# A change to a kernel

A Trainium2 kernel in raw Bass. Each change is traced through the code before it is run; then its result is given, and at the end why.

## The kernel

This version passes the check below. Parts that the changes do not touch are left out, as marked.

~~~python
from contextlib import ExitStack
import concourse.bass as bass
from concourse import mybir
from concourse.alu_op_type import AluOpType as ALU
F32 = mybir.dt.float32
F32R = mybir.dt.float32r
ACT = mybir.ActivationFunctionType
AX = mybir.AxisListType
P = 128
NB = 8
ROWS = 256
COLS = 512
BANK = 512
EPS = 1e-5
KEY_MASKED = -3.0e38
# ... lines 16 to 21 stand in the diff
def wait(eng, count, b, k, back=0):
# ... lines 23 to 28 stand in the diff
        run(b, False, False)
    run(NB, False, True)
def raw(ap):
    return ap.bitcast(F32)
# ... lines 33 to 36 left out
def attention_stage(nc, name, x_in, x_out, kv_in, weights, cols, ident_dram, *, head_dim, queries,
                    keys, halves=1, norm=False, self_kv=False, kv_also_q=False, key_mask=None,
                    fixed_mask=None, score_mask=None, channel_out=False, v_row=None, out_row=None,
                    norm_out=False, res_in=None):
    cols_dram, at_col, n_cols = cols
    NG = weights["o"].shape[0] // P
    CH = NG * P
    OW = weights["o"].shape[1]
    G = P // head_dim
    H = NG * G
    NI = queries // P
    NJ = keys // P
    II = BANK // keys
    SPG = NI // II
    QW = II * P
    UPG = SPG * G
    U = UPG * NG
    S = SPG * NG
# ... lines 55 to 57 left out
    VN = min(CH, BANK)
    NV = NJ * (CH // VN)
    KX = 4 if norm else 2
    KC = 0 if self_kv else kv_in.shape[1] // P
    scale = float(head_dim) ** -0.5
    from_x = [("x", k) for k in range(KX)]
    from_c = [("c", k) for k in range(KC)]
# ... lines 65 to 119 stand in the diff
            return ctx.enter_context(nc.sbuf_tensor(f"{name}_{what}", shape, dt))
        def pair(what, shape):
            return sb(what + "_high", shape, F32R), sb(what + "_low", shape, F32R)
        sems = []
        def sem(what):
            sems.append(nc.alloc_semaphore(f"{name}_{what}"))
            return sems[-1]
        def count(what, per):
            return Count(sem(what), per)
# ... lines 129 to 134 left out
        res = sb("res", [P, 2, COLS])
        if norm:
# ... lines 137 to 139 left out
            stats = sb("stats", [P, 2, 6])
            mean_var = sb("mean_var", [P, 2, 2])
            std = sb("std", [P, 2])
            rstd = sb("rstd", [P, 2])
        else:
            x2 = pair("x", [P, 2, COLS])
        if not self_kv:
            c_raw = sb("c_raw", [P, KC, keys])
            c2 = pair("c", [P, KC, keys])
        q_flat = sb("q_flat", [P, queries])
        q_part = sb("q_part", [P, queries], F32R)
# ... lines 151 to 159 stand in the diff
        inv_cols = sb("inv_cols", [P, QW])
        mixed32 = sb("mixed32", [P, 2, QW])
        mixed2 = pair("mixed", [P, NG, queries])
        y_sb = sb("y", [P, 2, COLS])
# ... lines 164 to 169 left out
        if key_mask is not None:
            mask_next = sb("mask_next", [P, keys], key_mask.dtype)
            mask_add = sb("mask_add", [P, 1, keys])
        elif masked:
            mask_mul = sb("mask_mul", [P, II, keys])
            mask_add = sb("mask_add", [P, II, keys])
# ... lines 176 to 189 stand in the diff
        ps_score = [ps(f"score{i}", [P, BANK]) for i in range(2)]
        ps_turn = [ps(f"turn{i}", [P, BANK]) for i in range(2)]
        ps_mix = [ps(f"mix{i}", [P, 2, BANK // 2]) for i in range(2)]
        w_loaded = [sem(f"weights_loaded{i}") for i in range(STAGING)]
        consts_in, x_loaded, c_loaded = sem("consts_in"), sem("x_loaded"), sem("c_loaded")
        res_loaded, mask_loaded = sem("res_loaded"), sem("mask_loaded")
        stored, setup = sem("stored"), sem("setup")
        passed_dve, passed_pool, passed_sp = sem("passed_dve"), sem("passed_pool"), sem("passed_sp")
        w_high, w_low = sem("weights_high"), sem("weights_low")
        in_ready = count("projected", len(in_items))
        scored, turned_ready, mix_ready = count("scored", U), count("turned", U), count("mixed", S + 2)
        stat_ready = count("stat_ready", 2)
        in_act, in_dve = count("in_taken_act", NG), count("in_taken_dve", len(in_dve_items))
        kept_act, kept_dve = count("turned_kept_act", U // 2), count("turned_kept_dve", U // 2)
        mix_taken, stat_taken = count("mix_taken", S + 2), count("stat_taken", 2)
        exped, maxed, inv_ready = count("exped", U), count("maxed", U), count("inverted", S)
        k_high, q_padded = count("k_high", NG), count("q_padded", NG)
# ... lines 207 to 212 left out
        sq_ready, std_n_ready, normed_out = count("squares", 1), count("std_n", 1), count("normed_out", 1)
        dve_chain = count("dve_chain", (2 if norm else 0) + 2 * S + (1 if norm_out else 0)
                          + (0 if not masked else U if key_mask is not None else 2 * U))
        pool_chain = count("pool_chain", 2 * NG + (1 if key_mask is not None else 0))
        n_setup = 2 + (1 if norm_out else 0) + (1 if HPT > 1 else 0) + (1 if fixed_mask is not None else 0)
        n_consts = 3 + (v_row is not None) + (out_row is not None) + (fixed_mask is not None)
        y_done, y_signals = (normed_out, 1) if norm_out else (mix_taken, S + 2)
        x_src = x_in.rearrange("b (k p) l -> b p k l", p=P)
        r_src = (x_in if res_in is None else res_in).rearrange("b (k p) l -> b p k l", p=P)
        y_dst = x_out.rearrange("b (k p) l -> b p k l", p=P)
# ... lines 223 to 229 stand in the diff
        for g in range(NG):
# ... lines 231 to 236 stand in the diff
                    yield x, kind, i, back
        with nc.Block() as block:
            @block.sync
            def _(sp):
                sp.dma_start(x_raw[:, :, :], x_src[0]).then_inc(x_loaded, 16)
                if not self_kv:
                    sp.dma_start(c_raw[:, :, :], c_src[0]).then_inc(c_loaded, 16)
                sp.dma_start(head_mask[:, :], weights["head_mask"]).then_inc(consts_in, 16)
                sp.dma_start(col[:, :], cols_dram).then_inc(consts_in, 16)
                sp.dma_start(ident[:, :], ident_dram).then_inc(consts_in, 16)
                if v_row is not None:
                    sp.dma_start(v_bias[:, :], v_row.partition_broadcast(P)).then_inc(consts_in, 16)
                if out_row is not None:
# ... lines 250 to 267 stand in the diff
                    else:
                        wait(sp, x_low, b, 0)
                    sp.dma_start(x_raw[:, :, :], x_src[b]).then_inc(x_loaded, 16)
                    if not self_kv:
                        wait(sp, c_low, b, 0)
                        sp.dma_start(c_raw[:, :, :], c_src[b]).then_inc(c_loaded, 16)
                    if key_mask is not None or score_mask is not None:
                        wait(sp, mask_ready, b, 0)
                        sp.sem_inc(passed_sp, 1)
                        mask_load(b)
                    wait(sp, y_done, b, y_signals, back=1)
                    sp.dma_start(y_dst[b - 1], y_sb[:, :, :]).then_inc(stored, 16)
                    sp.dma_start(res[:, :, :], r_src[b]).then_inc(res_loaded, 16)
                wait(sp, y_done, NB, y_signals, back=1)
                sp.dma_start(y_dst[NB - 1], y_sb[:, :, :]).then_inc(stored, 16)
                sp.wait_ge(stored, 16 * NB + 16)
            @block.gpsimd
            def _(pool):
                nc.gpsimd.memset(eps_col[:, :], EPS).then_inc(setup, 1)
# ... lines 287 to 291 left out
                nc.gpsimd.tensor_scalar(q_bias[:, :], col[:, at_col["q"]:at_col["q"] + NG], scale, 1.0,
                                        ALU.mult, ALU.mult).then_inc(setup, 1)
# ... lines 294 to 310 stand in the diff
                            for h in range(G):
                                nc.gpsimd.tensor_scalar(q2[0][:, i % 2, h, :], flat, head_mask[:, h:h + 1], 1.0,
                                                        ALU.mult, ALU.mult)
                            linked(nc.gpsimd.tensor_tensor(q_part[:, :], flat, raw(q_part[:, :]), ALU.subtract))
                            for h in range(G):
                                ins = nc.gpsimd.tensor_scalar(q2[1][:, i % 2, h, :], raw(q_part[:, :]),
                                                              head_mask[:, h:h + 1], 1.0, ALU.mult, ALU.mult)
                            ins.then_inc(q_padded.sem, 1)
                        elif kind == "mask" and (key_mask is not None or score_mask is not None):
                            pool.wait_ge(mask_loaded, 16 * b + 16)
                            wait(pool, maxed, b, 0)
                            pool.sem_inc(passed_pool, 1)
                            if key_mask is not None:
                                linked(nc.gpsimd.tensor_copy(mask_add[:, 0, :], mask_next[:, :]))
                                nc.gpsimd.tensor_scalar(mask_add[:, 0, :], mask_add[:, 0, :], -KEY_MASKED,
                                                        KEY_MASKED, ALU.mult, ALU.add).then_inc(mask_ready.sem, 1)
                            else:
                                nc.gpsimd.tensor_scalar(mask_mul[:, :, :], mask_next[:, :, :], 1.0, 1.0,
                                                        ALU.mult, ALU.mult)
                                nc.gpsimd.tensor_scalar(mask_add[:, :, :], mask_next[:, :, :], 10000.0, -10000.0,
                                                        ALU.mult, ALU.add).then_inc(mask_ready.sem, 1)
                        elif kind == "res" and out_row is not None:
                            pool.wait_ge(res_loaded, 16 * b + 16)
                            pool.sem_inc(passed_pool, 1)
# ... lines 335 to 358 stand in the diff
                        elif kind == "xsplit":
                            wait(act, in_dve, b, in_dve_items.index(("turnx", i)) + 1)
                            wait(act, in_ready, b, 0)
# ... lines 362 to 391 stand in the diff
                            g, st = divmod(i, SPG)
                            wait(act, mix_taken, b, i + 1, back)
                            nc.scalar.activation(mixed2[0][:, g, st * QW:(st + 1) * QW], mixed32[:, i % 2, :],
                                                 ACT.Copy).then_inc(mixed_high.sem, 1)
                        elif kind == "stat" and i == 0:
# ... lines 397 to 426 stand in the diff
                            wait(dve, high, b, 1)
                            nc.vector.tensor_tensor(dst[1][:, :, :], src[:, :, :], raw(dst[0][:, :, :]), ALU.subtract
                                                    ).then_inc(low.sem, 1)
                        elif kind == "stats":
# ... lines 431 to 443 stand in the diff
                            ins.then_inc(xn_ready.sem, 1)
                        elif kind == "turnx":
                            wait(dve, in_ready, b, in_items.index((kind, i)) + 1)
# ... lines 447 to 452 left out
                        elif kind == "xsplit":
                            wait(dve, x_high, b, i + 1)
                            nc.vector.tensor_tensor(x2[1][:, 2 * i:2 * i + 2, :], xt32[:, 2 * i:2 * i + 2, :],
# ... lines 456 to 462 stand in the diff
                                                           ALU.subtract).then_inc(in_dve.sem, 1)
# ... lines 464 to 470 stand in the diff
                                dst = v_sb[:, j, :].rearrange("p (t e w) -> p t e w", e=HPT, w=TW)
                                sv = src.rearrange("p (t e w) -> p t e w", e=HPT, w=wide)
# ... lines 473 to 477 left out
                            else:
                                ins = nc.vector.tensor_copy(v_sb[:, j, o * VN:(o + 1) * VN], src)
                            ins.then_inc(in_dve.sem, 1)
                        elif kind == "score":
# ... lines 482 to 524 stand in the diff
                        elif kind == "keep":
                            g, st = divmod(i, SPG)
                            at = slice(st * QW, (st + 1) * QW)
                            wait(dve, mixed_high, b, i + 1, back)
                            nc.vector.tensor_tensor(mixed2[1][:, g, at], mixed32[:, i % 2, :],
                                                    raw(mixed2[0][:, g, at]), ALU.subtract).then_inc(mixed_low.sem, 1)
                        elif kind == "out":
                            wait(dve, mix_ready, b, S + i + 1, back)
                            ps_out = ps_mix[i % 2][:, :, :].rearrange("p a n -> p (a n)")
                            if i == 0:
                                if out_row is not None:
                                    wait(dve, res_ready, b, 1, back)
                                else:
                                    dve.wait_ge(res_loaded, b * 16)
                                dve.wait_ge(stored, b * 16)
# ... lines 540 to 547 left out
                        elif kind == "stat" and i == 0:
                            wait(dve, stat_ready, b, 1, back)
                            for t in range(2):
                                ins = nc.vector.tensor_tensor(res[:, t, :], res[:, t, :], ps_in[bank_of[x]][:, :],
                                                              ALU.subtract)
# ... lines 553 to 565 stand in the diff
                iterations(dve, run)
            @block.tensor
            def _(pe):
                pe.wait_ge(consts_in, 16 * n_consts)
                pe.wait_ge(setup, n_setup)
                def bank_free(x, b, first, last):
# ... lines 572 to 579 left out
                    elif kind == "q":
                        wait(pe, in_act, b, i + 1, back)
# ... lines 582 to 586 left out
                def run(b, first, last):
                    seen = set()
                    def have(kinds):
                        for kind, _ in kinds:
                            if kind not in seen:
                                seen.add(kind)
                                wait(pe, x_low if kind == "x" else c_low, b, NXS if kind == "x" else 1)
                    def weights_split(which):
                        if first and which not in seen:
                            seen.add(which)
                            pe.wait_ge(w_low, pieces_through(which))
                    for x, kind, i, back in steps(first, last):
# ... lines 599 to 601 left out
                        if kind == "turnx":
# ... lines 603 to 605 left out
                                    a = (k % 2) * ROWS + t * P
                                    ins = nc.tensor.transpose(bank[:, a:a + P], xn[:, t, k * P:(k + 1) * P], ident[:, :])
# ... lines 608 to 615 stand in the diff
                                for m, s in enumerate(srcs):
                                    wb = h * len(srcs) + m
# ... lines 618 to 621 left out
                            ins.then_inc(in_ready.sem, 1)
                        elif kind == "v":
# ... lines 624 to 632 left out
                            ins.then_inc(in_ready.sem, 1)
                        elif kind == "score":
                            g, r = divmod(i, UPG)
                            st, h = divmod(r, G)
# ... lines 637 to 643 stand in the diff
                                              [part[:, g % 2, h, a:a + P] for part in q2],
                                              [part[:, g % 2, :] for part in k2], True, True)
                            ins.then_inc(scored.sem, 1)
                        elif kind == "turn":
                            wait(pe, exped, b, i + 1, back)
                            wait(pe, kept_act if i % 2 == 0 else kept_dve, b, i // 2, back)
                            for t in range(II):
# ... lines 651 to 657 stand in the diff
                            g, st = divmod(i, SPG)
                            wait(pe, inv_ready, b, i + 1, back)
                            wait(pe, mix_taken, b, i - 1, back)
                            wait(pe, kept_act, b, (i + 1) * G // 2, back)
                            wait(pe, kept_dve, b, (i + 1) * G // 2, back)
                            if i == 0:
                                wait(pe, in_dve, b, in_dve_items.index(("v", NV - 1)) + 1, back)
# ... lines 665 to 691 left out
                        elif kind == "stat" and i < 2:
# ... lines 693 to 696 left out
                            src = res if i == 0 else sq
# ... lines 698 to 708 left out
def mlp_stage(nc, name, x_in, x_out, w_up, w_down, out_row, cols, ident_dram):
# ... lines 710 to 713 left out
    plan, banks = [], []
# ... lines 715 to 723 left out
    NP = len(banks)
    act_items = [p for p in range(NP) if banks[p] == "act"]
    dve_items = [p for p in range(NP) if banks[p] == "dve"]
    with ExitStack() as ctx:
        def sb(what, shape, dt=F32):
            return ctx.enter_context(nc.sbuf_tensor(f"{name}_{what}", shape, dt))
        sems = []
        def sem(what):
            sems.append(nc.alloc_semaphore(f"{name}_{what}"))
# ... lines 733 to 739 left out
        res = sb("res", [P, 2, COLS])
# ... lines 741 to 743 left out
        y_sb = sb("y", [P, 2, COLS])
        stats = sb("stats", [P, 2, 6])
        mean_var = sb("mean_var", [P, 2, 2])
        std = sb("std", [P, 2])
        rstd = sb("rstd", [P, 2])
# ... lines 749 to 753 left out
        res_loaded = sem("res_loaded")
        stored = sem("stored")
# ... lines 756 to 758 left out
        chain = sem("dve_chain")
# ... lines 760 to 768 left out
        with nc.Block() as block:
# ... lines 770 to 858 left out
            def _(pe):
# ... lines 860 to 862 left out
                with pe.Fori(0, NB) as b:
                    for kind, i, p in plan:
                        q = p - NBANK
                        items, c = (act_items, took_act) if banks[q % NP] == "act" else (dve_items, took_dve)
# ... lines 867 to 938 left out
def layout(i):
# ... lines 940 to 944 left out
    def turned(m):
# ... lines 946 to 988 left out
~~~

## The check

Each version is built for the chip and then run in the instruction-level simulator with its race detector on. The run must end, and the outputs must be finite and agree with the reference within bounds. A version can fail by a data race, a semaphore race, a deadlock, NaN or inf, wrong values, a read of memory that it has not written, or a refusal by the build. The simulator fills memory that was never written with NaN and refuses most reads of bytes that still belong to an earlier tile.

## Change 1, to the kernel above

~~~diff
--- before.py
+++ after.py
@@ -16,6 +16,8 @@
 LOWEST = -3.4e38
 TURN_LAG = 2
 MIX_LAG = 4
+SLOTS = 4
+STAT_AT = (7, 9, 11, 13)
 class Count:
     def __init__(self, sem, per):
         self.sem, self.per = sem, per
@@ -23,6 +25,10 @@
     value = b * count.per + (k - back * count.per)
     if not (isinstance(value, int) and value <= 0):
         eng.wait_ge(count.sem, value)
+def chain_value(b, count, done, chained):
+    if "first" not in chained:
+        return done
+    return b * count.per + (done + chained["first"] - count.per)
 def iterations(eng, run):
     run(0, True, False)
     with eng.Fori(1, NB) as b:
@@ -65,55 +71,61 @@
     q_from = from_x + (from_c if kv_also_q else [])
     kv_from = q_from if (self_kv or kv_also_q) else from_c
     masked = key_mask is not None or fixed_mask is not None or score_mask is not None
+    BACK = UPG if UPG > 2 * MIX_LAG - 1 else 2 * UPG
+    first_back = U - BACK
+    aside = {}
+    def put(p, *items):
+        aside.setdefault(p, []).extend(items)
+    if norm:
+        put(-BACK, ("stats", 0))
+        put(-BACK + 1, ("root", 0))
+        if not self_kv:
+            put(-BACK + 2, ("split", "c"))
+        put(-BACK + 2, ("norm", 0))
+        put(-BACK + 3, ("turnx", 0), ("turnx", 1))
+        put(-BACK + 4, ("xsplit", 0), ("xsplit", 1))
+        put(-BACK + 5, ("q", 0))
+    else:
+        q_at = -max(2 * G, 5)
+        put(q_at - 3, ("split", "x"))
+        put(q_at - 2, ("split", "c"))
+        put(q_at, ("q", 0))
+    put(-2, ("k", 0))
+    for i in range(NV):
+        put(MIX_LAG - 1 + i * G // NV, ("v", i))
+    put(first_back - 1, ("res", 0))
     plan = []
-    fill = {}
-    if self_kv or kv_also_q:
-        fill = {0: [("stats", 0)] if norm else [("split", "x"), ("split", "c")],
-                1: [("norm", 0), ("turnx", 0), ("turnx", 1), ("xsplit", 0), ("xsplit", 1)] if norm else [],
-                3: [("q", 0)]}
-    else:
-        fill = {0: [("split", "c")] + ([("stats", 0)] if norm else [("split", "x")]),
-                1: [("norm", 0)] if norm else [],
-                2: [("turnx", 0), ("turnx", 1), ("xsplit", 0), ("xsplit", 1)] if norm else [],
-                3: [("q", 0)]}
-    first = U - UPG
-    for j in range(UPG + MIX_LAG + 2):
-        if j < UPG:
-            plan.append(("score", first + j, 1))
-        plan += [(kind, i, 0) for kind, i in fill.get(j, [])]
-        if j - TURN_LAG < UPG:
-            plan.append(("turn", first + j - TURN_LAG, 1))
-        if j == UPG:
+    for p in range(-BACK, first_back):
+        def at_unit(kind, x, per=1):
+            total = U // per
+            return (kind, x % total, 1 if x < 0 else 0)
+        n = p % U
+        g, r = divmod(n, UPG)
+        if r == 0 and g + 1 < NG:
+            plan.append(("q", g + 1, int(p < 0)))
+        if p == 0:
             plan.append(("mask", 0, 0))
-            plan.append(("k", 0, 0))
-        m = first + j - MIX_LAG
-        if m < U and m % G == G - 1:
-            plan.append(("mix", m // G, 1))
-        if m <= U and m % G == 0:
-            plan.append(("keep", m // G - 1, 1))
-    plan += [("v", i, 0) for i in range(NV)]
-    plan += [("out", 0, 1), ("out", 1, 1), ("res", 0, 0)]
-    for n in range(first):
-        g, r = divmod(n, UPG)
-        if r == 0:
-            plan.append(("q", g + 1, 0))
-        plan.append(("score", n, 0))
-        if r == 0:
-            plan.append(("k", g + 1, 0))
-        if n >= TURN_LAG:
-            plan.append(("turn", n - TURN_LAG, 0))
-        if norm_out and n in (1, 4, 7):
-            plan.append(("stat", (1, 4, 7).index(n), 1))
-        m = n - MIX_LAG
-        if m >= 0 and m % G == G - 1:
-            plan.append(("mix", m // G, 0))
-        if m > 0 and m % G == 0:
-            plan.append(("keep", m // G - 1, 0))
+        plan.append(at_unit("score", p))
+        if r == 0 and g + 1 < NG:
+            plan.append(("k", g + 1, int(p < 0)))
+        before = [item for item in aside.get(p, []) if item[0] != "v"]
+        plan += [(kind, i, 0) for kind, i in before]
+        plan.append(at_unit("turn", p - TURN_LAG))
+        m = p - MIX_LAG
+        if m % G == 0:
+            plan.append(at_unit("keep", m // G - 1, G))
+        if p in (MIX_LAG, MIX_LAG + max(1, G // 2)):
+            plan.append(("out", int(p > MIX_LAG), 1))
+        if m % G == G - 1:
+            plan.append(at_unit("mix", m // G, G))
+        plan += [(kind, i, 0) for kind, i in aside.get(p, []) if kind == "v"]
+        if norm_out and p in STAT_AT:
+            plan.append(("stat", STAT_AT.index(p), 1))
     bank_users = [x for x, (kind, i, _) in enumerate(plan)
                   if kind in ("q", "k", "v", "turnx") or (kind == "stat" and i < 2)]
     assert len(bank_users) % 2 == 0
     bank_of = {x: n % 2 for n, x in enumerate(bank_users)}
-    in_items = [plan[x][:2] for x in bank_users if plan[x][0] != "stat"]
+    in_items = [plan[x][:2] for back in (0, 1) for x in bank_users if plan[x][0] != "stat" and plan[x][2] == back]
     in_dve_items = [it for it in in_items if it[0] != "q"]
     with ExitStack() as ctx:
         def sb(what, shape, dt=F32):
@@ -151,9 +163,9 @@
         q2 = pair("q", [P, 2, G, queries])
         k2 = pair("k", [P, 2, keys])
         v_sb = sb("v", [P, NJ, H * TW if HPT > 1 else CH])
-        probs = sb("probs", [P, 3, BANK])
+        probs = sb("probs", [P, SLOTS, BANK])
         turned = sb("turned", [P, 2, G, BANK])
-        neg_max = sb("neg_max", [P, 4, II])
+        neg_max = sb("neg_max", [P, SLOTS, II])
         row_sum = sb("row_sum", [P, 2, II, G])
         inv_sum = sb("inv_sum", [P, 2, II, G])
         inv_wide = sb("inv_wide", [P, 2, II, P])
@@ -176,14 +188,15 @@
             if score_mask is not None:
                 mask_next = sb("mask_next", [P, II, keys])
         if masked:
-            s_masked = sb("s_masked", [P, 3, BANK])
-            row_max = sb("row_max", [P, 4, II])
+            s_masked = sb("s_masked", [P, SLOTS, BANK])
+            row_max = sb("row_max", [P, SLOTS, II])
         if norm_out:
             ones = sb("ones", [P, P])
             sq = y_sb
-            std_n = sb("std_n", [P, COLS])
-        STAGING = 4
-        stage_of = turned[:, :, :, :].rearrange("p a g n -> p (a g) n")
+            rstd_n = y_sb[:, 1, :]
+        staging = ([turned[:, a, g, :] for a in range(2) for g in range(2)] + [probs[:, a, :] for a in range(2)]
+                   + [y_sb[:, a, :] for a in range(2)])
+        STAGING = len(staging)
         def ps(what, shape):
             return ctx.enter_context(nc.psum_tensor(f"{name}_{what}", shape, F32))
         ps_in = [ps(f"in{i}", [P, BANK]) for i in range(2)]
@@ -223,7 +236,7 @@
         if not self_kv:
             c_src = kv_in.rearrange("b (k p) l -> b p k l", p=P)
         pieces = []
-        for which, n_from in (("k", len(kv_from)), ("q", len(q_from)), ("v", len(kv_from))):
+        for which, n_from in (("q", len(q_from)), ("k", len(kv_from)), ("v", len(kv_from))):
             for h in range(halves):
                 for i in range(n_from):
                     pieces.append((which, h * n_from + i, weights[which][h][i]))
@@ -231,6 +244,8 @@
             pieces.append(("o", g, weights["o"][g * P:(g + 1) * P, :]))
         def pieces_through(which):
             return max(n for n, (kind, _, _) in enumerate(pieces) if kind == which) + 1
+        def sets_mixed(k):
+            return k if k > 0 else k - 2
         def steps(first, last):
             for x, (kind, i, back) in enumerate(plan):
                 if not (first and back) and not (last and not back):
@@ -250,18 +265,19 @@
                     sp.dma_start(o_bias[:, :], out_row.partition_broadcast(P)).then_inc(consts_in, 16)
                 if fixed_mask is not None:
                     sp.dma_start(mask_mul[:, :, :], fixed_mask).then_inc(consts_in, 16)
-                for n, (which, block_i, src) in enumerate(pieces):
-                    if n >= STAGING:
-                        sp.wait_ge(w_low, n - STAGING + 1)
-                    sp.dma_start(stage_of[:, n % STAGING, 0:src.shape[1]], src).then_inc(w_loaded[n % STAGING], 16)
-                sp.sem_inc(stored, 16)
                 def mask_load(b):
                     if key_mask is not None:
                         sp.dma_start(mask_next[:, :], key_mask[b].partition_broadcast(P)).then_inc(mask_loaded, 16)
                     elif score_mask is not None:
                         sp.dma_start(mask_next[:, :, :], score_mask(b)).then_inc(mask_loaded, 16)
-                mask_load(0)
-                sp.dma_start(res[:, :, :], r_src[0]).then_inc(res_loaded, 16)
+                for n, (which, block_i, src) in enumerate(pieces):
+                    if n == pieces_through("k"):
+                        mask_load(0)
+                        sp.dma_start(res[:, :, :], r_src[0]).then_inc(res_loaded, 16)
+                    if n >= STAGING:
+                        sp.wait_ge(w_low, n - STAGING + 1)
+                    sp.dma_start(staging[n % STAGING][:, 0:src.shape[1]], src).then_inc(w_loaded[n % STAGING], 16)
+                sp.sem_inc(stored, 16)
                 with sp.Fori(1, NB) as b:
                     if norm:
                         wait(sp, xn_ready, b, 0)
@@ -294,17 +310,18 @@
                 if fixed_mask is not None:
                     nc.gpsimd.tensor_scalar(mask_add[:, :, :], mask_mul[:, :, :], 10000.0, -10000.0,
                                             ALU.mult, ALU.add).then_inc(setup, 1)
+                chained = {}
                 def run(b, first, last):
-                    link = [0]
+                    done = [0]
                     def linked(ins):
-                        link[0] += 1
+                        done[0] += 1
                         ins.then_inc(pool_chain.sem, 1)
-                        wait(pool, pool_chain, b, link[0])
+                        pool.wait_ge(pool_chain.sem, chain_value(b, pool_chain, done[0], chained))
                         pool.sem_inc(passed_pool, 1)
                     for _, kind, i, back in steps(first, last):
                         if kind == "q":
-                            wait(pool, in_act, b, i + 1)
-                            wait(pool, scored, b, (i - 1) * UPG)
+                            wait(pool, in_act, b, i + 1, back)
+                            wait(pool, scored, b, (i - 1) * UPG, back)
                             pool.sem_inc(passed_pool, 1)
                             flat = q_flat[:, :]
                             linked(nc.gpsimd.tensor_scalar(q_part[:, :], flat, 1.0, 1.0, ALU.mult, ALU.mult))
@@ -335,24 +352,32 @@
                             for t in range(2):
                                 ins = nc.gpsimd.tensor_tensor(res[:, t, :], res[:, t, :], o_bias[:, :], ALU.add)
                             ins.then_inc(res_ready.sem, 1)
+                    if first:
+                        chained["first"] = done[0]
                 iterations(pool, run)
             @block.scalar
             def _(act):
-                for n, (which, i, src) in enumerate(pieces):
-                    act.wait_ge(w_loaded[n % STAGING], 16 * (n // STAGING + 1))
-                    nc.scalar.activation(w[which][0][:, i, :], stage_of[:, n % STAGING, 0:src.shape[1]], ACT.Copy
-                                         ).then_inc(w_high, 1)
+                split_until = [0]
+                def split_weights(which):
+                    for n in range(split_until[0], pieces_through(which)):
+                        kind, i, src = pieces[n]
+                        act.wait_ge(w_loaded[n % STAGING], 16 * (n // STAGING + 1))
+                        nc.scalar.activation(w[kind][0][:, i, :], staging[n % STAGING][:, 0:src.shape[1]], ACT.Copy
+                                             ).then_inc(w_high, 1)
+                        split_until[0] = n + 1
                 act.wait_ge(consts_in, 16 * n_consts)
                 act.wait_ge(setup, n_setup)
                 def run(b, first, last):
                     for x, kind, i, back in steps(first, last):
+                        if first and kind in ("q", "k", "score"):
+                            split_weights("o" if kind == "score" else kind)
                         if kind == "split":
                             src, dst, loaded, high = ((x_raw, x2, x_loaded, x_high) if i == "x"
                                                       else (c_raw, c2, c_loaded, c_high))
                             act.wait_ge(loaded, 16 * b + 16)
                             wait(act, in_ready, b, 0)
                             nc.scalar.activation(dst[0][:, :, :], src[:, :, :], ACT.Copy).then_inc(high.sem, 1)
-                        elif kind == "norm":
+                        elif kind == "root":
                             wait(act, mv_ready, b, 1)
                             nc.scalar.activation(std[:, :], mean_var[:, :, 1], ACT.Sqrt, bias=eps_col[:, 0:1]
                                                  ).then_inc(std_ready.sem, 1)
@@ -362,30 +387,29 @@
                             nc.scalar.activation(x2[0][:, 2 * i:2 * i + 2, :], xt32[:, 2 * i:2 * i + 2, :], ACT.Copy
                                                  ).then_inc(x_high.sem, 1)
                         elif kind == "q":
-                            wait(act, in_ready, b, in_items.index((kind, i)) + 1)
-                            wait(act, q_padded, b, i)
+                            wait(act, in_ready, b, in_items.index((kind, i)) + 1, back)
+                            wait(act, q_padded, b, i, back)
                             nc.scalar.activation(q_flat[:, :], ps_in[bank_of[x]][:, 0:queries], ACT.Identity,
                                                  bias=q_bias[:, i:i + 1], scale=scale).then_inc(in_act.sem, 1)
                         elif kind == "k":
-                            wait(act, in_ready, b, in_items.index((kind, i)) + 1)
-                            wait(act, scored, b, (i - 1) * UPG)
+                            wait(act, in_ready, b, in_items.index((kind, i)) + 1, back)
+                            wait(act, scored, b, (i - 1) * UPG, back)
                             c = at_col["k"] + i
                             nc.scalar.activation(k2[0][:, i % 2, :], ps_in[bank_of[x]][:, 0:keys], ACT.Identity,
                                                  bias=col[:, c:c + 1]).then_inc(k_high.sem, 1)
                         elif kind == "score":
                             wait(act, maxed, b, i + 1, back)
-                            wait(act, turned_ready, b, i - 2, back)
+                            wait(act, turned_ready, b, i + 1 - SLOTS, back)
                             wait(act, inv_ready, b, i // G - 1, back)
-                            src = s_masked[:, i % 3, :] if masked else ps_score[i % 2][:, :]
+                            src = s_masked[:, i % SLOTS, :] if masked else ps_score[i % 2][:, :]
                             for t in range(II):
                                 ins = nc.scalar.activation(
-                                    probs[:, i % 3, t * keys:(t + 1) * keys], src[:, t * keys:(t + 1) * keys],
-                                    ACT.Exp, bias=neg_max[:, i % 4, t:t + 1],
+                                    probs[:, i % SLOTS, t * keys:(t + 1) * keys], src[:, t * keys:(t + 1) * keys],
+                                    ACT.Exp, bias=neg_max[:, i % SLOTS, t:t + 1],
                                     accum_out=row_sum[:, (i // G) % 2, t, i % G:i % G + 1])
                             ins.then_inc(exped.sem, 1)
                         elif kind == "turn" and i % 2 == 0:
                             wait(act, turned_ready, b, i + 1, back)
-                            wait(act, mix_ready, b, i // G - 1, back)
                             nc.scalar.activation(turned[:, (i // G) % 2, i % G, :], ps_turn[i % 2][:, :], ACT.Copy
                                                  ).then_inc(kept_act.sem, 1)
                         elif kind == "keep":
@@ -397,30 +421,34 @@
                             act.wait_ge(stored, b * 16)
                             wait(act, stat_taken, b, 1, back)
                             nc.scalar.activation(sq[:, :, :], res[:, :, :], ACT.Square).then_inc(sq_ready.sem, 1)
-                        elif kind == "stat" and i == 1:
+                        elif kind == "stat" and i == 2:
                             wait(act, stat_taken, b, 2, back)
-                            nc.scalar.activation(std_n[:, :], std_n[:, :], ACT.Sqrt).then_inc(std_n_ready.sem, 1)
+                            nc.scalar.activation(rstd_n, rstd_n, ACT.Sqrt).then_inc(std_n_ready.sem, 1)
                 iterations(act, run)
             @block.vector
             def _(dve):
-                for n, (which, i, src) in enumerate(pieces):
-                    dve.wait_ge(w_high, n + 1)
-                    nc.vector.tensor_tensor(w[which][1][:, i, :], stage_of[:, n % STAGING, 0:src.shape[1]],
-                                            raw(w[which][0][:, i, :]), ALU.subtract).then_inc(w_low, 1)
+                split_until = [0]
+                def split_weights(which):
+                    for n in range(split_until[0], pieces_through(which)):
+                        kind, i, src = pieces[n]
+                        dve.wait_ge(w_high, n + 1)
+                        nc.vector.tensor_tensor(w[kind][1][:, i, :], staging[n % STAGING][:, 0:src.shape[1]],
+                                                raw(w[kind][0][:, i, :]), ALU.subtract).then_inc(w_low, 1)
+                        split_until[0] = n + 1
                 dve.wait_ge(consts_in, 16 * n_consts)
                 dve.wait_ge(setup, n_setup)
                 chained = {}
                 def run(b, first, last):
                     done = [0]
-                    def linked(ins, back, apart=False):
+                    def linked(ins, apart=False):
                         done[0] += 1
                         ins.then_inc(dve_chain.sem, 1)
-                        left = chained.get("first", 0)
-                        value = done[0] if first else b * dve_chain.per + (done[0] + left - dve_chain.per)
-                        dve.wait_ge(dve_chain.sem, value)
+                        dve.wait_ge(dve_chain.sem, chain_value(b, dve_chain, done[0], chained))
                         if apart:
                             dve.sem_inc(passed_dve, 1)
                     for x, kind, i, back in steps(first, last):
+                        if first and kind in ("q", "k", "score"):
+                            split_weights("o" if kind == "score" else kind)
                         if kind == "split":
                             src, dst, high, low = ((x_raw, x2, x_high, x_low) if i == "x"
                                                    else (c_raw, c2, c_high, c_low))
@@ -431,13 +459,13 @@
                             dve.wait_ge(x_loaded, 16 * b + 16)
                             for t in range(2):
                                 ins = nc.vector.bn_stats(stats[:, t, :], x_raw[:, t, :])
-                            linked(ins, back, apart=True)
+                            linked(ins, apart=True)
                             for t in range(2):
                                 ins = nc.vector.bn_aggr(mean_var[:, t, :], stats[:, t, :])
                             ins.then_inc(mv_ready.sem, 1)
                         elif kind == "norm":
                             wait(dve, std_ready, b, 1)
-                            linked(nc.vector.reciprocal(rstd[:, :], std[:, :]), back)
+                            linked(nc.vector.reciprocal(rstd[:, :], std[:, :]))
                             for t in range(2):
                                 ins = nc.vector.tensor_scalar(xn[:, t, :], x_raw[:, t, :], mean_var[:, t, 0:1],
                                                               rstd[:, t:t + 1], ALU.subtract, ALU.mult)
@@ -456,7 +484,7 @@
                                                     raw(x2[0][:, 2 * i:2 * i + 2, :]), ALU.subtract
                                                     ).then_inc(x_low.sem, 1)
                         elif kind == "k":
-                            wait(dve, k_high, b, i + 1)
+                            wait(dve, k_high, b, i + 1, back)
                             c = at_col["k"] + i
                             nc.vector.scalar_tensor_tensor(k2[1][:, i % 2, :], ps_in[bank_of[x]][:, 0:keys],
                                                            col[:, c:c + 1], raw(k2[0][:, i % 2, :]), ALU.add,
@@ -464,7 +492,7 @@
                         elif kind == "v":
                             j, o = i % NJ, i // NJ
                             wait(dve, in_ready, b, in_items.index((kind, i)) + 1)
-                            wait(dve, mix_ready, b, -2)
+                            wait(dve, mix_ready, b, sets_mixed(0))
                             src = ps_in[bank_of[x]][:, 0:VN]
                             if HPT > 1:
                                 wide = TW // HPT
@@ -482,43 +510,41 @@
                             if i == 0 and (key_mask is not None or score_mask is not None):
                                 wait(dve, mask_ready, b, 1)
                             wait(dve, scored, b, i + 1, back)
-                            wait(dve, exped, b, i - 2, back)
+                            wait(dve, exped, b, i + 1 - SLOTS, back)
                             if key_mask is not None:
                                 dve.sem_inc(passed_dve, 1)
                             s = ps_score[i % 2][:, :].rearrange("p (t k) -> p t k", t=II)
                             if not masked:
-                                nc.vector.tensor_reduce(neg_max[:, i % 4, :], s, AX.X, ALU.max, negate=True
+                                nc.vector.tensor_reduce(neg_max[:, i % SLOTS, :], s, AX.X, ALU.max, negate=True
                                                         ).then_inc(maxed.sem, 1)
                             else:
-                                sm = s_masked[:, i % 3, :].rearrange("p (t k) -> p t k", t=II)
+                                sm = s_masked[:, i % SLOTS, :].rearrange("p (t k) -> p t k", t=II)
                                 if key_mask is None:
-                                    linked(nc.vector.tensor_tensor(sm, s, mask_mul[:, :, :], ALU.mult), back, apart=True)
+                                    linked(nc.vector.tensor_tensor(sm, s, mask_mul[:, :, :], ALU.mult), apart=True)
                                 for t in range(II):
                                     ins = nc.vector.tensor_tensor_reduce(
                                         sm[:, t, :], s[:, t, :] if key_mask is not None else sm[:, t, :],
                                         mask_add[:, 0 if key_mask is not None else t, :],
-                                        1.0, LOWEST, ALU.add, ALU.max, row_max[:, i % 4, t:t + 1])
-                                linked(ins, back)
-                                nc.vector.tensor_scalar(neg_max[:, i % 4, :], row_max[:, i % 4, :], -1.0, None,
+                                        1.0, LOWEST, ALU.add, ALU.max, row_max[:, i % SLOTS, t:t + 1])
+                                linked(ins)
+                                nc.vector.tensor_scalar(neg_max[:, i % SLOTS, :], row_max[:, i % SLOTS, :], -1.0, None,
                                                         ALU.mult).then_inc(maxed.sem, 1)
                         elif kind == "turn":
                             if i % 2 == 1:
                                 wait(dve, turned_ready, b, i + 1, back)
-                                wait(dve, mix_ready, b, i // G - 1, back)
                                 nc.vector.tensor_copy(turned[:, (i // G) % 2, i % G, :], ps_turn[i % 2][:, :]
                                                       ).then_inc(kept_dve.sem, 1)
                             if i % G == G - 1:
                                 s = i // G
                                 wait(dve, exped, b, i + 1, back)
-                                wait(dve, mix_ready, b, s - 1, back)
-                                linked(nc.vector.reciprocal(inv_sum[:, s % 2, :, :], row_sum[:, s % 2, :, :]), back)
+                                linked(nc.vector.reciprocal(inv_sum[:, s % 2, :, :], row_sum[:, s % 2, :, :]))
                                 src = inv_sum[:, s % 2, :, :].unsqueeze(3).to_broadcast([P, II, G, head_dim])
                                 dst = inv_wide[:, s % 2, :, :].rearrange("p t (g d) -> p t g d", g=G)
                                 nc.vector.tensor_copy(dst, src).then_inc(inv_ready.sem, 1)
                         elif kind == "mix":
                             wait(dve, mix_ready, b, i + 1, back)
                             wait(dve, mix_taken, b, i, back)
-                            linked(nc.vector.tensor_copy(inv_cols[:, :], ps_mix[i % 2][:, 1, 0:QW]), back)
+                            linked(nc.vector.tensor_copy(inv_cols[:, :], ps_mix[i % 2][:, 1, 0:QW]))
                             wait(dve, mixed_low, b, i - 1, back)
                             nc.vector.tensor_tensor(mixed32[:, i % 2, :], ps_mix[i % 2][:, 0, 0:QW],
                                                     inv_cols[:, :], ALU.mult).then_inc(mix_taken.sem, 1)
@@ -553,13 +579,13 @@
                             ins.then_inc(stat_taken.sem, 1)
                         elif kind == "stat" and i == 1:
                             wait(dve, stat_ready, b, 2, back)
-                            nc.vector.tensor_scalar(std_n[:, :], ps_in[bank_of[x]][:, :], 1.0, EPS, ALU.mult, ALU.add
+                            nc.vector.tensor_scalar(rstd_n, ps_in[bank_of[x]][:, :], 1.0, EPS, ALU.mult, ALU.add
                                                     ).then_inc(stat_taken.sem, 1)
-                        elif kind == "stat" and i == 2:
+                        elif kind == "stat" and i == 3:
                             wait(dve, std_n_ready, b, 1, back)
-                            linked(nc.vector.reciprocal(std_n[:, :], std_n[:, :]), back)
+                            linked(nc.vector.reciprocal(rstd_n, rstd_n))
                             for t in range(2):
-                                ins = nc.vector.tensor_tensor(y_sb[:, t, :], res[:, t, :], std_n[:, :], ALU.mult)
+                                ins = nc.vector.tensor_tensor(y_sb[:, t, :], res[:, t, :], rstd_n, ALU.mult)
                             ins.then_inc(normed_out.sem, 1)
                     if first:
                         chained["first"] = done[0]
@@ -608,8 +634,9 @@
                             ins.then_inc(in_ready.sem, 1)
                         elif kind in ("q", "k"):
                             srcs = q_from if kind == "q" else kv_from
-                            have(srcs)
-                            weights_split(kind)
+                            if not back:
+                                have(srcs)
+                                weights_split(kind)
                             hl = (queries if kind == "q" else keys) // halves
                             for h in range(halves):
                                 at = slice(h * hl, (h + 1) * hl)
@@ -637,7 +664,7 @@
                             if r == 0:
                                 wait(pe, q_padded, b, g + 1, back)
                                 wait(pe, in_dve, b, in_dve_items.index(("k", g)) + 1, back)
-                            wait(pe, exped, b, i - 1, back)
+                            wait(pe, maxed if masked else exped, b, i - 1, back)
                             for t in range(II):
                                 a = (st * II + t) * P
                                 ins = product(nc, ps_score[i % 2][:, t * keys:(t + 1) * keys],
@@ -651,7 +678,7 @@
                                 for jc in range(NJ):
                                     a = (jc * II + t) * P
                                     c = t * keys + jc * P
-                                    ins = nc.tensor.transpose(ps_turn[i % 2][:, a:a + P], probs[:, i % 3, c:c + P],
+                                    ins = nc.tensor.transpose(ps_turn[i % 2][:, a:a + P], probs[:, i % SLOTS, c:c + P],
                                                               ident[:, :])
                             ins.then_inc(turned_ready.sem, 1)
                         elif kind == "mix":
~~~

### Trace

1. Hunks in order.
- New `SLOTS = 4`, `STAT_AT`, and `chain_value`.
- `plan` becomes one ring of positions p from -BACK to U-BACK-1. Late q/k groups may carry back=1, and `in_items` is reordered to match.
- `probs`, `neg_max`, `s_masked` and `row_max` get 4 slots. `std_n` is replaced by `rstd_n = y_sb[:, 1, :]`.
- Staging becomes 8 buffers (4 of `turned`, 2 of `probs`, 2 of `y_sb`), and pieces go q, k, v, o. The first mask and `res` loads move before the v pieces.
- The pool chain uses `chain_value`, and q/k waits carry `back`.
- Weight splitting turns lazy. "root" is split from "norm".
- The `mix_ready` waits before writing `turned` and `inv_sum` go. A masked score waits on `maxed`. Stat becomes four steps.

2. Does each ring position map to the right iteration? `at_unit` gives `x % total` with back 1 when x < 0. At p=0 the turn is unit -2, so U-2 with back 1. At p=3 the mix is x=-1, so S-1 with back 1. At p=4 the keep is S-1 with back 1. p covers U consecutive values, so each unit appears once, and run(0) plus run(NB) complete the set. The mapping holds.

3. `mix_ready` counts S mixes and then 2 outs. PE order is mix S-1 at p=3, out 0 at p=4, out 1 at 4+max(1,G//2), mix 0 at p=G+3. For G=2, out 1 and mix 0 share p=5, and "out" is appended first. For G=4 they fall at 6 and 7, for G=8 at 8 and 11. The counts stay monotone.

4. Do q/k items with back=1 spoil the `in_ready` order? With BACK=UPG, p=-BACK has g=NG-1, so none are made. With BACK=2*UPG, q(NG-1) and k(NG-1) sit at p=-BACK, ahead of every aside item of the new iteration. `in_items` lists back 0 and then back 1, which is the counting order. The split waits `in_ready, b, 0`, value b*per, which includes k(NG-1), so x2 is not overwritten early.

5. The removed wait on `turned[:, (i // G) % 2, ...]`. Set s reuses the slot of set s-2. PE issues mix s-2 at p=sG-G+3 and turn sG at p=sG+2. For G=2 that is 2s+1 before 2s+2. ACT and DVE still wait `turned_ready >= i+1`. The Trainium skill's TensorE page says matmuls start and complete in program order, so the transpose's increment implies mix s-2 has finished reading. For `inv_wide[s%2]`, the DVE passed its own "mix" item s-2, with `wait(dve, mix_ready, b, i + 1, back)`, at p=sG-G+3, before p=sG+G+1. The order survives.

6. Slots. `probs[i%4]` was last used by unit i-4, and `turned_ready >= i+1-4` is exactly i-3 completions. `s_masked` and `neg_max` wait `exped >= i-3`. Across the wrap, i=0 meets slot 0 of unit U-4 when 4 divides U, with value bU-3. PE score i reuses `ps_score[i%2]`. In the masked case ACT reads `s_masked`, so only the DVE reads the bank, and `maxed >= i-1` comes after that read of unit i-2. No reader is left out.

7. Group buffers. q0 of b waits `scored >= bU-UPG`, so group NG-2 is done. With q_at=-5 and UPG=4, score -5 precedes q0 at the same p. Neither can block itself.

8. v: the last mix at p=3 is appended before v. The DVE waits `sets_mixed(0)` = -2, value b(S+2)-2, so all S mixes of b-1 are done. v items sit at p=3 to G+2, before mix 0 at G+3, which waits for the last v in `in_dve`. `ps_mix[0]` at mix 0 waits b(S+2)-1, which covers out 0. Mix 1 waits b(S+2), which covers out 1.

9. Staging. Piece n>=8 waits `w_low >= n-7`, so piece n-8 has been read by both engines, and `w_loaded[n%8]` reaches 16*(n//8+1). Can `probs` or `turned` be overwritten while the DVE still splits? The first exp waits `maxed`, and the DVE signals it only after `split_weights("o")`. The first `turned` write is later still. `y_sb` is first written for out, or with norm_out at stat 0, later again. DMA writes to `staging` are all consumed by then.

10. Startup deadlock? The DVE reaches q after stats, norm and turnx, none of which needs weights. At kind "q" both engines split q, though the DVE has no q body. PE then runs q0, and k follows alike. Mask 0 is loaded at n == pieces_through("k"), before v, and the SP waits there only on q/k splits made before score 0. Score 0 then splits v and o on both engines. No cycle appears.

11. Chains. In run b the value is b*per + done + first - per, and actual increments before it are first + (b-1)*per. These are equal. Run NB fits the same formula. Only the owning engine increments each.

12. norm_out: ACT writes all of `sq`, PE reads it, and the DVE writes `rstd_n` after `stat_ready` 2. ACT takes the root after `stat_taken` 2. The DVE reciprocal is linked. The t=0 product reads `rstd_n` and writes row 0; t=1 overwrites row 1 elementwise in place, last. Every handoff between engines has its semaphore.

13. Positions depend on unseen shapes. Stat 0 at p=7 would precede out 1 at p=8 if G=8, and `put(q_at - 3, ...)` falls outside the ring for G=4 with UPG=8. The stage calls are left out, as is most of `bank_free`. Printed lines do not show such a shape, so this stays a risk. G=2 with UPG=8 gives q_at-3 = -8 = -BACK, and G=4 with UPG=16 gives -11; both fit. Norm with BACK=8 gives q0 at -3 and k0 at -2.

14. Space: `probs` and `s_masked` grow 2 KiB each per partition and `std_n` returns 2 KiB. That is small growth, with no total formable.

15. Weighing: no certain fault was found. The riskiest access is the write to `turned` without its mix wait, closed by `wait(act, turned_ready, b, i + 1, back)` and matmul order. Remaining danger is a stage shape that drops or misorders an item, which would show as a hang. The forecast is a pass.

Verdict before the run: it passes the check (chance of passing: 75 in 100).

### Result

The version passed the check.

## Why change 1 passed

A near version deadlocked:

~~~text
DeadlockException: Deadlock detected!
simulate(): machine quiescent with 15 timeline(s) still parked — deadlock:
  Core 0: ACT waits for PE, PE waits for ACT.
  The program has branches, so an instruction said to be still to come may never run.
  Core 0: ACT is stuck at I-757 (Activation, kernel.py:412): l0_mixed (Sem123) is 8 and must be >= 9. PE I-2851 (Matmult, kernel.py:701) adds 1 on each pass of its loop, and PE is stuck in that loop at I-3485; 16 more instructions would add to it.
[cut]
~~~

From that version to this one:

~~~diff
--- before.py
+++ after.py
@@ -245,4 +245,6 @@
         def pieces_through(which):
             return max(n for n, (kind, _, _) in enumerate(pieces) if kind == which) + 1
+        def sets_mixed(k):
+            return k if k > 0 else k - 2
         def steps(first, last):
             for x, (kind, i, back) in enumerate(plan):
@@ -409,5 +411,4 @@
                         elif kind == "turn" and i % 2 == 0:
                             wait(act, turned_ready, b, i + 1, back)
-                            wait(act, mix_ready, b, i // G - 1, back)
                             nc.scalar.activation(turned[:, (i // G) % 2, i % G, :], ps_turn[i % 2][:, :], ACT.Copy
                                                  ).then_inc(kept_act.sem, 1)
@@ -492,5 +493,5 @@
                             j, o = i % NJ, i // NJ
                             wait(dve, in_ready, b, in_items.index((kind, i)) + 1)
-                            wait(dve, mix_ready, b, -2)
+                            wait(dve, mix_ready, b, sets_mixed(0))
                             src = ps_in[bank_of[x]][:, 0:VN]
                             if HPT > 1:
@@ -532,5 +533,4 @@
                             if i % 2 == 1:
                                 wait(dve, turned_ready, b, i + 1, back)
-                                wait(dve, mix_ready, b, i // G - 1, back)
                                 nc.vector.tensor_copy(turned[:, (i // G) % 2, i % G, :], ps_turn[i % 2][:, :]
                                                       ).then_inc(kept_dve.sem, 1)
@@ -538,5 +538,4 @@
                                 s = i // G
                                 wait(dve, exped, b, i + 1, back)
-                                wait(dve, mix_ready, b, s - 1, back)
                                 linked(nc.vector.reciprocal(inv_sum[:, s % 2, :, :], row_sum[:, s % 2, :, :]))
                                 src = inv_sum[:, s % 2, :, :].unsqueeze(3).to_broadcast([P, II, G, head_dim])
~~~

`mix_ready` counts S mixes, then 2 outs. In the new ring the outs of iteration b-1 come late: turn 0 is at p=2, mix S-1 at p=3, out 0 at p=4.

The near version kept `wait(act, mix_ready, b, i // G - 1, back)`. For turn 0 it asks for b*(S+2)-1, which includes out 0. PE reaches out 0 only after turn 2, which stands earlier at p=4 and waits for `kept_act`, the increment ACT gives after turn 0. ACT and PE wait on each other. The message fits: `l0_mixed` is 8 and must be >= 9, likely b=1 and S=8 (S is not printed). The DVE wait on `turned` asks for the same count at turn 1, at p=3, before out 0. The one on `inv_sum` asks for it at p=G+1, which comes before out 0 only when G is 2.

Removing them stays safe. The slot needs only mix s-2, which PE issues at p=(s-1)G+3, before turn sG at p=sG+2 when G is at least 2. `wait(act, turned_ready, b, i + 1, back)` then covers it. The deciding rule comes from the Trainium skill's TensorE page: matmuls complete in program order. `inv_wide` is covered by the DVE's own earlier mix item, with `wait(dve, mix_ready, b, i + 1, back)`. `sets_mixed(0)` is still -2, so it alters nothing.

On a chip. No chip run of this version is shown, and a pass in the simulator leaves that open.

The trace in hindsight. The forecast was right. Step 5 decided it: for G=2, mix s-2 at 2s+1 comes before turn sG at 2s+2, and the recount agrees. Step 3 placed the outs at p=4 and later, but no step asked what the removed waits would have done there, which is the deadlock. The pass settles the doubt in step 13 for the shapes the check uses: no misplaced item made a run fail. G=4 with UPG=8, where `put(q_at - 3, ...)` would leave the ring, is not run as far as the printed lines show. Step 13 rested on left-out stage calls and `bank_free`; step 14 could form no space total.

To carry over. When a software pipeline is reordered so that late items of one iteration follow early items of the next, recompute each wait on a counter they share; a wait can safely be taken out if a wait that stays, such as one on a later in-order matmul's signal, already implies the same read has finished.
